# Second-level Strassen-Winograd for two of the last batch's output-projection products, with half-bank eviction and a shorter warm-up

A Trainium2 kernel in Tile, reviewed for correctness before it was run.

## The reference

~~~python
import numpy as np
import jax
import jax.numpy as jnp
def _softmax(x, axis=-1):
    return jax.nn.softmax(x, axis=axis)
def _gelu(x):
    return jax.nn.gelu(x, approximate=True)
def _silu(x):
    return jax.nn.silu(x)
def _sigmoid(x):
    return jax.nn.sigmoid(x)
def _layernorm(x, axis=-1, eps=1e-05):
    m = jnp.mean(x, axis=axis, keepdims=True)
    v = jnp.var(x, axis=axis, keepdims=True)
    return (x - m) / jnp.sqrt(v + eps)
def _scatter_add(tgt, idx, src, axis=0):
    return tgt.at[idx].add(src)
def _segment_sum(src, seg, n):
    return jax.ops.segment_sum(src, seg, n)
kernel_name = 'mk_xattn_seq_d1_seqx_r2_d3dc25'
def setup_inputs(seed: int=0):
    np.random.seed(seed)
    _w = jnp.asarray
    def _rec_inputs():
        import jax
        import jax.numpy as jnp
        _rk = jax.random.key(seed)
        x = -0.0003929 + 0.9999 * jax.random.normal(jax.random.fold_in(_rk, 1), (8, 512, 1024), jnp.float32)
        _lenS = 512 - jax.random.randint(jax.random.fold_in(_rk, 7), (8,), 0, max(1, 512 // 4) + 1, jnp.int32)
        _lenS2 = 512 - jax.random.randint(jax.random.fold_in(_rk, 8), (8,), 0, max(1, 512 // 4) + 1, jnp.int32)
        _ctx_2048P = jax.random.normal(jax.random.fold_in(_rk, 11), (8, 16, 1024), jnp.float32)
        _ctx_2048c = jax.random.dirichlet(jax.random.fold_in(_rk, 511), 0.3 * jnp.ones((16,), jnp.float32), (8, 512))
        _ctx_2048t = jnp.einsum('bsk,bkd->bsd', _ctx_2048c, _ctx_2048P)
        _ctx_2048t = _ctx_2048t * jax.lax.rsqrt(jnp.mean(jnp.square(_ctx_2048t)) + 1e-12) * 0.953939
        ctx_2048 = 2.81802e-05 + 1.00001 * (_ctx_2048t + 0.3 * jax.random.normal(jax.random.fold_in(_rk, 611), (8, 512, 1024), jnp.float32))
        return (x, ctx_2048)
    x, ctx_2048 = _rec_inputs()
    def _L0_xattn_setup():
        import jax, jax.numpy as jnp
        import numpy as np
        B, C1, C2, N = (8, 512, 512, 1024)
        D = C2 // 8
        key = jax.random.key(seed)
        ks = jax.random.split(key, 8)
        s1 = 1.0 / np.sqrt(C1)
        s2 = 1.0 / np.sqrt(C2)
        return {'x1': jax.random.normal(ks[0], (B, C1, N), jnp.float32), 'x2': jax.random.normal(ks[1], (B, C2, N), jnp.float32), 'Wq': jax.random.uniform(ks[2], (D, C1), jnp.float32, -s1, s1), 'bq': jax.random.uniform(ks[3], (D,), jnp.float32, -s1, s1), 'Wk': jax.random.uniform(ks[4], (D, C2), jnp.float32, -s2, s2), 'bk': jax.random.uniform(ks[5], (D,), jnp.float32, -s2, s2), 'Wv': jax.random.uniform(ks[6], (C1, C2), jnp.float32, -s2, s2), 'bv': jax.random.uniform(ks[7], (C1,), jnp.float32, -s2, s2)}
    _L0_xattn_all = _L0_xattn_setup()
    _L0_xattn_in = {k: v for k, v in _L0_xattn_all.items() if k in ('Wq', 'bq', 'Wk', 'bk', 'Wv', 'bv')}
    del _L0_xattn_all
    return {'x': x, 'ctx_2048': ctx_2048, 'L0_xattn_Wq': _L0_xattn_in['Wq'], 'L0_xattn_bq': _L0_xattn_in['bq'], 'L0_xattn_Wk': _L0_xattn_in['Wk'], 'L0_xattn_bk': _L0_xattn_in['bk'], 'L0_xattn_Wv': _L0_xattn_in['Wv'], 'L0_xattn_bv': _L0_xattn_in['bv']}
def reference(x, ctx_2048, L0_xattn_Wq, L0_xattn_bq, L0_xattn_Wk, L0_xattn_bk, L0_xattn_Wv, L0_xattn_bv):
    import jax
    import jax.numpy as jnp
    def _L0_xattn_ref(x1, x2, Wq, bq, Wk, bk, Wv, bv):
        import jax, jax.numpy as jnp
        import numpy as np
        B, C1, C2, N = (8, 512, 512, 1024)
        D = C2 // 8
        q = jnp.einsum('bcn,dc->bnd', x1, Wq) + bq
        k = jnp.einsum('bcn,dc->bdn', x2, Wk) + bk[:, None]
        v = jnp.einsum('bcn,dc->bdn', x2, Wv) + bv[:, None]
        attn = jax.nn.softmax(jnp.einsum('bnd,bdm->bnm', q, k), axis=2)
        attn_out = jnp.einsum('bcm,bnm->bcn', v, attn)
        return attn_out + x1
    x = _L0_xattn_ref(x, ctx_2048, L0_xattn_Wq, L0_xattn_bq, L0_xattn_Wk, L0_xattn_bk, L0_xattn_Wv, L0_xattn_bv)
    return x
_drawn_inputs = setup_inputs
def setup_inputs(seed=0):
    import zlib
    import numpy as np
    out = dict(_drawn_inputs(seed))
    spreads = {}
    factors = {'L0_xattn_bq': 2.746, 'L0_xattn_bk': 8.0}
    for name, (base, spread) in spreads.items():
        noise = np.random.default_rng([zlib.crc32(name.encode()), seed]).standard_normal(out[name].shape)
        drawn = base * np.exp(spread * noise) if base else spread * noise
        out[name] = jnp.asarray(drawn.astype(out[name].dtype))
    for name, factor in factors.items():
        out[name] = (out[name] * factor).astype(out[name].dtype)
    return out
~~~

## The kernel before

This version passed the check below.

~~~python
from contextlib import ExitStack
import concourse.bass as bass
import concourse.tile as tile
from concourse import mybir
from concourse.bass import ts
from concourse.bass_isa import ReduceOp
from concourse._compat import with_exitstack
F32 = mybir.dt.float32
AF = mybir.ActivationFunctionType
ALU = mybir.AluOpType
@with_exitstack
def kernel_body(
    ctx: ExitStack,
    tc: tile.TileContext,
    x1: bass.AP,
    x2: bass.AP,
    x2T: bass.AP,
    wqk: bass.AP,
    bqk: bass.AP,
    wvT: bass.AP,
    bv: bass.AP,
    out: bass.AP,
):
    nc = tc.nc
    P = 128
    B, C, N = x1.shape
    D = wqk.shape[3]
    CT = C // P
    H = 512
    MH = N // P // 2
    WARM = 12
    lo, hi = slice(0, D), slice(D, 2 * D)
    const = ctx.enter_context(tc.tile_pool(name="const", bufs=1))
    sb = ctx.enter_context(tc.tile_pool(name="sb", bufs=1))
    dram = ctx.enter_context(
        tc.tile_pool(name="dram", bufs=2, space=bass.MemoryType.DRAM)
    )
    ps_s = ctx.enter_context(
        tc.tile_pool(name="ps_s", bufs=2, space=bass.MemoryType.PSUM)
    )
    ps_a = ctx.enter_context(
        tc.tile_pool(name="ps_a", bufs=1, space=bass.MemoryType.PSUM)
    )
    wqk_sb = const.tile([P, 2, CT, D], F32, name="wqk_sb")
    bqk_sb = const.tile([P, 2], F32, name="bqk_sb")
    wq_sb, wk_sb = wqk_sb[:, 0], wqk_sb[:, 1]
    bq_sb, bk_sb = bqk_sb[:, 0:1], bqk_sb[:, 1:2]
    bv_sb = const.tile([P, CT], F32, name="bv_sb")
    w = {
        k: const.tile([P, 2, C // 2], F32, name=f"w_{k}")
        for k in ("11", "12", "21", "22", "S1", "S2", "S4")
    }
    def load_values():
        for r in range(2):
            for k in range(2):
                nc.sync.dma_start(w[f"{r + 1}{k + 1}"], wvT[r, k])
    def left_sums(a, *ks):
        for k in ks:
            x, y, op = {
                "S1": ("21", "22", ALU.add),
                "S2": ("11", "S1", ALU.subtract),
                "S3": ("11", "21", ALU.subtract),
                "S4": ("12", "S2", ALU.add),
            }[k]
            nc.vector.tensor_tensor(a["21" if k == "S3" else k], a[x], a[y], op)
            if k == "S3":
                a["S3"] = a["21"]
    class Batch:
        def __init__(self, b):
            self.b = b
            self.a, self.e, self.t, self.y, self.o = {}, {}, {}, {}, {}
            self.mx, self.top, self.den, self.few, self.rden = {}, {}, {}, {}, {}
            self.tmp, self.bank = {}, {}
            self.inner = {}
    def load_x(s, x):
        s.x = sb.tile([P, CT, N], F32, tag="x", name=f"x_{s.b}_{x.tensor.name}")
        for c in range(CT):
            nc.sync.dma_start(s.x[:, c, :], x[s.b, ts(c, P), :])
    def load_a(s, *ks):
        for k in ks:
            s.a[k] = sb.tile(
                [P, MH, C // 2], F32, tag=f"a{k}", name=f"a{k}_{s.b}", bufs=1 + (k[0] == "2")
            )
            nc.sync.dma_start(s.a[k], x2T[s.b, int(k[0]) - 1, int(k[1]) - 1])
    def sum_a(s, *ks):
        for k in ks:
            if k != "S3":
                s.a[k] = sb.tile([P, MH, C // 2], F32, tag=f"a{k}", name=f"a{k}_{s.b}")
        left_sums(s.a, *ks)
    def project(s, nm, w_sb, bank=None):
        if bank:
            ps = ps_a.tile([P, H], F32, tag=bank, name=f"ps_{nm}_{s.b}")
        else:
            ps = ps_s.tile([P, 2, H], F32, tag="sc", name=f"ps_{nm}_{s.b}")[:, 0, :]
        for c in range(CT):
            for h, r in ((0, lo), (1, hi)):
                nc.tensor.matmul(
                    ps[r, :],
                    w_sb[:, c, :],
                    s.x[:, c, ts(h, H)],
                    start=(c == 0),
                    stop=(c == CT - 1),
                )
        return ps
    def queries(s):
        ps = project(s, "q", wq_sb)
        s.q = sb.tile([P, N], F32, tag="q", name=f"q_{s.b}", bufs=2)
        for h, r, o in ((0, lo, hi), (1, hi, lo)):
            nc.scalar.activation(
                s.q[r, ts(h, H)], ps[r, :], AF.Identity, bias=bq_sb[r, :]
            )
        for h, r, o in ((0, lo, hi), (1, hi, lo)):
            nc.scalar.dma_start(s.q[o, ts(h, H)], s.q[r, ts(h, H)])
    def keys(s, bank=None):
        ps = project(s, "k", wk_sb, bank)
        s.k = sb.tile([P, H], F32, tag="k", name=f"k_{s.b}", bufs=2)
        nc.scalar.activation(s.k, ps, AF.Identity, bias=bk_sb)
    def scores(s, h, i, bank=None):
        if i == 0:
            s.e[h] = sb.tile([P, 2, MH, H], F32, tag=f"e{h}", name=f"e_{s.b}_{h}")
        e = s.e[h]
        if bank:
            whole = None
            ps = [
                ps_a.tile([P, H], F32, tag=f"{bank}{g}", name=f"ps_s{bank}{g}_{s.b}_{h}_{i}")
                for g in range(2)
            ]
        else:
            whole = ps_s.tile([P, 2, H], F32, tag="sc", name=f"ps_s_{s.b}_{h}_{i}")
            ps = [whole[:, g, :] for g in range(2)]
        for g, r in ((0, lo), (1, hi)):
            nc.tensor.matmul(
                ps[g], s.k[r, ts(i, P)], s.q[r, ts(h, H)], start=True, stop=True
            )
        def copy():
            if bank:
                for g in range(2):
                    nc.scalar.copy(e[:, g, i, :], ps[g])
            else:
                nc.scalar.copy(e[:, :, i, :], whole)
        copy.ps = ps
        return copy
    def fold(s, h, i, kind, op):
        e = s.e[h]
        if i == 1:
            s.mx[h] = sb.tile([P, 2, H], F32, tag="fold", name=f"{kind}_{s.b}_{h}", bufs=2)
        f = s.mx[h]
        nc.vector.tensor_tensor(f, e[:, :, 0, :] if i == 1 else f, e[:, :, i, :], op)
    def fold_halves(s, h, op):
        f = s.mx[h]
        nc.vector.tensor_tensor(f[:, 0, :], f[:, 0, :], f[:, 1, :], op)
    def highest(s, h, halves=True):
        if halves:
            fold_halves(s, h, ALU.max)
        s.top[h] = sb.tile([P, H], F32, tag="top", name=f"top_{s.b}_{h}", bufs=2)
        nc.gpsimd.partition_all_reduce(s.top[h], s.mx[h][:, 0, :], P, ReduceOp.max)
    def total(s, h):
        fold_halves(s, h, ALU.add)
        s.den[h] = sb.tile([P, H], F32, tag="den", name=f"den_{s.b}_{h}", bufs=2)
        nc.gpsimd.partition_all_reduce(s.den[h], s.mx[h][:, 0, :], P, ReduceOp.add)
        s.few[h] = sb.tile([P, H // P], F32, tag="few", name=f"few_{s.b}_{h}", bufs=2)
        nc.gpsimd.dma_start(
            s.few[h], s.den[h][0:1, :].rearrange("o (p f) -> o p f", p=P)
        )
    def shares(s, h):
        nc.vector.reciprocal(s.few[h], s.few[h])
        row = dram.tile([1, H], F32, tag="row", name=f"row_{s.b}_{h}")
        nc.gpsimd.dma_start(row.rearrange("o (p f) -> (o p) f", p=P), s.few[h])
        s.rden[h] = s.den[h]
        nc.gpsimd.dma_start(s.rden[h], row.broadcast_to([P, H]))
    def first_exponentials(s, g, i):
        e = s.e[0][:, g, i, :]
        nc.vector.tensor_tensor(e, e, s.top[0], ALU.subtract)
        nc.scalar.activation(e, e, AF.Exp)
    def lower(s, h, i):
        e = s.e[h][:, :, i, :]
        top = s.top[h].unsqueeze(1).to_broadcast([P, 2, H])
        nc.vector.tensor_tensor(e, e, top, ALU.subtract)
    def exponential(s, h, i):
        e = s.e[h][:, :, i, :]
        nc.scalar.activation(e, e, AF.Exp)
    def exponentials(s, h, i):
        lower(s, h, i)
        exponential(s, h, i)
    def right_sums(t, k):
        x, y = {"T1": ("12", "11"), "T2": ("T1", "22"), "T3": ("22", "12"), "T4": ("21", "T2")}[k]
        nc.vector.tensor_tensor(t[k], t[x], t[y], ALU.add if k == "T4" else ALU.subtract)
    def open_t(s):
        for n in ("T1", "T2"):
            s.t[n] = sb.tile([P, MH, H], F32, tag=f"e{n}", name=f"e{n}_{s.b}")
        e0, e1 = s.e[0], s.e[1]
        s.t |= {"11": e0[:, 0], "12": e1[:, 0], "21": e0[:, 1], "22": e1[:, 1]}
        s.t["T3"] = s.t["12"]
    def sum_t4(s):
        s.t["T4"] = t4 = sb.tile([P, MH, H], F32, tag="eT4", name=f"eT4_{s.b}")
        if s.b < 2:
            sum_e(s, "T4")
            return
        for i in (0, 2):
            nc.scalar.copy(t4[:, i : i + 2, :], s.t["21"][:, i : i + 2, :])
        for i in (0, 2):
            nc.gpsimd.dma_start(t4[:, i : i + 2, :], s.t["T2"][:, i : i + 2, :], accum_op=ALU.add)
    def sum_e(s, *ks):
        for i in (0, 2):
            part = {n: v[:, i : i + 2, :] for n, v in s.t.items()}
            for k in ks:
                right_sums(part, k)
    def sum_y(s, k):
        if k == "T1":
            for n in ("T1", "T2", "T4"):
                s.y[n] = sb.tile([P, 2, H], F32, tag=f"y{n}", name=f"y{n}_{s.b}")
            s.y["T3"] = s.y["12"]
        right_sums(s.y, k)
    HALVES = left, right = slice(0, H // 2), slice(H // 2, H)
    MULT = {
        1: ("11", "11", "a", True),
        2: ("12", "21", "c", True),
        6: ("S2", "T2", "a", False),
        7: ("S3", "T3", "c", True),
        5: ("S1", "T1", "a", False),
        3: ("S4", "22", "a", False),
        4: ("22", "T4", "c", False),
    }
    def multiply(s, stage, i, left, right, n_k, last=False, hook=None):
        ka, kb, bank, opens = MULT[i]
        for j in range(2):
            if opens:
                s.bank[bank, j] = ps_a.tile(
                    [P, H], F32, tag=f"{bank}{j}", name=f"ps_{stage}{bank}{j}_{s.b}_{i}"
                )
            ps = s.bank[bank, j]
            for n in HALVES if last and j else (slice(0, H),):
                for k in range(n_k):
                    nc.tensor.matmul(
                        ps[:, n],
                        left[ka][:, k, ts(j, P)],
                        right[kb][:, k, n],
                        start=opens and k == 0,
                        stop=i in (2, 3, 4) and k == n_k - 1,
                        skip_group_check=True,
                    )
            if i in (1, 6, 5):
                if j == 0:
                    s.tmp[i] = sb.tile([P, 2, H], F32, tag=f"u{i}", name=f"u{stage}{i}_{s.b}")
                nc.scalar.copy(s.tmp[i][:, j, :], ps)
                if hook and j == 0:
                    hook()
    LEFT = (
        ("S1", "21", "22", ALU.add),
        ("S2", "11", "S1", ALU.subtract),
        ("S3", "11", "21", ALU.subtract),
        ("S4", "12", "S2", ALU.add),
    )
    RIGHT = (
        ("T1", "12", "11", ALU.subtract),
        ("T2", "T1", "22", ALU.subtract),
        ("T3", "22", "12", ALU.subtract),
        ("T4", "21", "T2", ALU.add),
    )
    def inner_left(s, i, x, tag):
        v = {f"{p + 1}{q + 1}": x[:, ts(q, MH // 2), ts(p, P)] for p in range(2) for q in range(2)}
        sums = sb.tile([P, 4, MH // 2, P], F32, tag=tag, name=f"aI{i}_{s.b}")
        for z, (k, x, y, op) in enumerate(LEFT):
            v[k] = sums[:, z]
            nc.vector.tensor_tensor(v[k], v[x], v[y], op)
        s.inner[i] = v
    def inner_right(s, i, x, *tags):
        v = {
            f"{q + 1}{r + 1}": x[:, ts(q, MH // 2), ts(r, H // 2)] for q in range(2) for r in range(2)
        }
        shape = [P, 4 // len(tags), MH // 2, H // 2]
        sums = [sb.tile(shape, F32, tag=t, name=f"eI{i}{t}_{s.b}") for t in tags]
        for z, (k, x, y, op) in enumerate(RIGHT):
            v[k] = sums[z // shape[1]][:, z % shape[1]]
            nc.vector.tensor_tensor(v[k], v[x], v[y], op)
        s.inner[i, "t"] = v
    def inner_product(s, i, z, ps, opens, *copies):
        ka, kb, _, _ = MULT[z]
        for k in range(MH // 2):
            nc.tensor.matmul(
                ps,
                s.inner[i][ka][:, k, :],
                s.inner[i, "t"][kb][:, k, :],
                start=opens and k == 0,
                stop=z in (2, 3, 4) and k == MH // 2 - 1,
                skip_group_check=True,
            )
        for copy in copies:
            nc.scalar.copy(copy, ps)
    def inner_bank(s, i, z):
        return ps_s.tile([P, 2, H], F32, tag="sc", name=f"ps_i{i}{z}_{s.b}")[:, 0, left]
    def multiply_2(s):
        chain = ps_a.tile([P, H // 2], F32, tag="c0", name=f"ps_i20_{s.b}")
        second = ps_a.tile([P, H // 2], F32, tag="c1", name=f"ps_i21_{s.b}")
        third = inner_bank(s, 2, 2)
        uv = sb.tile([P, 4, H // 2], F32, tag="i2", name=f"i2_{s.b}")
        u, v = uv[:, 0:2], uv[:, 2:4]
        for z, ps, opens, *copies in (
            (1, chain, True, v[:, 0, :]),
            (2, second, True),
            (6, chain, False, u[:, 0, :]),
            (7, third, True, v[:, 1, :]),
            (5, chain, False, u[:, 1, :]),
            (4, third, False),
            (3, chain, False),
        ):
            inner_product(s, 2, z, ps, opens, *copies)
        def evict():
            u0, u1 = s.tmp[1][:, 0, :], s.tmp[1][:, 1, :]
            s.y["11"] = y = sb.tile([P, 2, H], F32, tag="y11", name=f"y11_{s.b}")
            for out, x, z in (
                (u0[:, left], u0[:, left], v[:, 0, :]),
                (y[:, 0, left], second, u0[:, left]),
                (u1, u1, u.rearrange("p a n -> p (a n)")),
                (y[:, 1, right], v[:, 1, :], u1[:, right]),
                (y[:, 1, left], third, u1[:, left]),
                (y[:, 0, right], chain, u0[:, right]),
            ):
                nc.vector.tensor_tensor(out, x, z, ALU.add)
        return evict
    def multiply_onto(s, i, d_tag, v_tag, hooks={}):
        bank, opens = MULT[i][2:]
        if opens:
            for j in range(2):
                s.bank[bank, j] = ps_a.tile([P, H], F32, tag=f"{bank}{j}", name=f"ps_y{bank}{j}_{s.b}_{i}")
        b0, b1 = (s.bank[bank, j] for j in range(2))
        chain, third = inner_bank(s, i, 0), inner_bank(s, i, 2)
        d = sb.tile([P, 2, 2, H // 2], F32, tag=d_tag, name=f"d{i}_{s.b}", bufs=1 + (d_tag == "a21"))
        v = sb.tile([P, 2, H], F32, tag=v_tag, name=f"v{i}_{s.b}")[:, 0, left]
        steps = {
            1: (chain, True, d[:, 0, 0, :]),
            7: (third, True, v),
            6: (chain, False, d[:, 1, 0, :]),
            2: (b0[:, left], opens),
            5: (chain, False, d[:, 0, 1, :], d[:, 1, 1, :]),
            4: (b1[:, left], opens),
            3: (b0[:, right], False),
        }
        for z in (1, 2, 7, 6, 4, 5, 3) if opens else (1, 7, 6, 2, 5, 4, 3):
            inner_product(s, i, z, *steps[z])
            if z in hooks:
                hooks[z]()
        def complete():
            both = v.unsqueeze(1).to_broadcast([P, 2, H // 2])
            nc.vector.tensor_tensor(d[:, 1], d[:, 1], both, ALU.add)
        return d.rearrange("p j a n -> p j (a n)"), complete
    def multiply_4(s):
        d, complete = multiply_onto(s, 4, "u5" if s.b < B - 1 else "a21", "r")
        complete()
        for j in range(2):
            u6 = s.tmp[6][:, j, :]
            nc.vector.tensor_tensor(u6, u6, d[:, j, :], ALU.add)
    def multiply_7(s, hooks):
        d, complete = multiply_onto(s, 7, "i2", "y12", hooks)
        def add():
            complete()
            for k in (5, 6):
                nc.vector.tensor_tensor(s.tmp[k], s.tmp[k], d, ALU.add)
        return add
    def multiply_3(s, hooks):
        d, complete = multiply_onto(s, 3, "u1", "r", hooks)
        def evict():
            complete()
            s.y["12"] = y = sb.tile([P, 2, H], F32, tag="y12", name=f"y12_{s.b}")
            for j in (1, 0):
                nc.vector.tensor_tensor(y[:, j, :], s.bank["a", j], d[:, j, :], ALU.add)
        return evict
    RESULT = {"11": ("c", 1), "22": ("c", 5), "12": ("a", None), "21": ("c", 6)}
    def evict_y(s, k, steps=(1, 2)):
        bank, add = RESULT[k]
        rden = s.rden.get(int(k[1]) - 1)
        if 1 in steps:
            s.y[k] = sb.tile([P, 2, H], F32, tag=f"y{k}", name=f"y{k}_{s.b}")
        y = s.y[k]
        alone = 7 in s.inner and add in (5, 6)
        for step in steps:
            for j in range(2):
                if step == 1:
                    ps, n = s.bank[bank, j], left if alone and j else slice(0, H)
                    nc.vector.tensor_tensor(y[:, j, n], ps[:, n], s.tmp[add][:, j, n], ALU.add)
                elif alone and j:
                    for x, n in ((y, left), (s.tmp[add], right)):
                        nc.vector.tensor_tensor(y[:, j, n], x[:, j, n], rden[:, n], ALU.mult)
                else:
                    nc.vector.tensor_tensor(y[:, j, :], y[:, j, :], rden, ALU.mult)
    def evict_o(s, k):
        bank, add = RESULT[k]
        r, h = int(k[0]) - 1, int(k[1]) - 1
        def at(x):
            return x[s.b, 2 * r * P : 2 * (r + 1) * P, ts(h, H)].rearrange("(t p) n -> p t n", p=P)
        def bias(j):
            return bv_sb[:, 2 * r + j : 2 * r + j + 1]
        if s.b == B - 1 and add is None:
            for j, n, engine in (
                (0, slice(0, H), nc.sync), (1, left, nc.scalar), (1, right, nc.sync)
            ):
                o = s.x[:, 2 * r + j, ts(h, H)][:, n]
                nc.vector.scalar_tensor_tensor(
                    o, s.bank[bank, j][:, n], bias(j), o, ALU.add, ALU.add
                )
                engine.dma_start(out[s.b, ts(2 * r + j, P), ts(h, H)][:, n], o)
            return
        if s.b == B - 1:
            o = s.x[:, 2 * r : 2 * r + 2, ts(h, H)]
            for j in range(2):
                nc.vector.scalar_tensor_tensor(
                    o[:, j, :], s.bank[bank, j], bias(j), o[:, j, :], ALU.add, ALU.add
                )
            for j in range(2):
                nc.vector.tensor_tensor(o[:, j, :], o[:, j, :], s.tmp[add][:, j, :], ALU.add)
                nc.sync.dma_start(out[s.b, ts(2 * r + j, P), ts(h, H)], o[:, j, :])
            return
        if add is None:
            o = sb.tile([P, 2, H], F32, tag="r", name=f"r_{s.b}")
            for j in range(2):
                nc.scalar.activation(o[:, j, :], s.bank[bank, j], AF.Identity, bias=bias(j))
        else:
            o = s.tmp[add]
            for j in range(2):
                nc.vector.scalar_tensor_tensor(
                    o[:, j, :], s.bank[bank, j], bias(j), o[:, j, :], ALU.add, ALU.add
                )
        nc.gpsimd.dma_start(o, at(x1), accum_op=ALU.add)
        nc.sync.dma_start(at(out), o)
    def add_tile(s, h, i):
        nc.gpsimd.dma_start(s.mx[h], s.e[h][:, :, i, :], accum_op=ALU.add)
    def copy_first(s, h):
        s.mx[h] = sb.tile([P, 2, H], F32, tag="fold", name=f"sum_{s.b}_{h}", bufs=2)
        nc.scalar.copy(s.mx[h], s.e[h][:, :, 0, :])
    def start_sum(s, h):
        copy_first(s, h)
        for i in range(1, MH if s.b > 1 else 2):
            add_tile(s, h, i)
    def sums(s, h):
        for i in range(1, MH):
            fold(s, h, i, "sum", ALU.add)
        total(s, h)
    def head_queries(s, x_sb, h, bank=None):
        if bank:
            ps = ps_a.tile([P, H], F32, tag=bank, name=f"ps_q_{s.b}_{h}")
        else:
            ps = ps_s.tile([P, 2, H], F32, tag="sc", name=f"ps_q_{s.b}_{h}")[:, 0, :]
        def add(*tiles):
            for c in tiles:
                for r in (lo, hi):
                    nc.tensor.matmul(
                        ps[r, :], wq_sb[:, c, :], x_sb[:, c, ts(h, H)], start=(c == 0), stop=(c == CT - 1)
                    )
            if c == CT - 1:
                nc.scalar.activation(s.q[:, ts(h, H)], ps, AF.Identity, bias=bq_sb)
        return add
    def head_keys(s, n, bank):
        ps = ps_a.tile([P, H], F32, tag=bank, name=f"ps_k{bank}_{s.b}")
        def add(*tiles):
            for c in tiles:
                for h, r in ((0, lo), (1, hi)):
                    nc.tensor.matmul(
                        ps[r, n], wk_sb[:, c, :], s.x[:, c, ts(h, H)][:, n], start=(c == 0), stop=(c == CT - 1)
                    )
            if c == CT - 1:
                nc.scalar.activation(s.k[:, n], ps[:, n], AF.Identity, bias=bk_sb)
        return add
    def head(s):
        s.q = sb.tile([P, N], F32, tag="q", name=f"q_{s.b}", bufs=2)
        s.k = sb.tile([P, H], F32, tag="k", name=f"k_{s.b}", bufs=2)
        x1_sb = sb.tile([P, CT, N], F32, tag="x", name="x1_head")
        x2_sb = sb.tile([P, 2, MH, H], F32, tag="e1", name="x2_head")
        s.x = x2_sb.rearrange("p a (b t) n -> p (a b) (t n)", t=2)
        def load_x1(c, h):
            nc.sync.dma_start(
                x1_sb[:, c : c + 2, ts(h, H)],
                x1[s.b, c * P : (c + 2) * P, ts(h, H)].rearrange("(t p) n -> p t n", p=P),
            )
        nc.gpsimd.dma_start(bqk_sb, bqk)
        nc.gpsimd.dma_start(bv_sb, bv)
        nc.scalar.dma_start(wqk_sb, wqk)
        warm = const.tile([P, P], F32, name="warm")
        nc.vector.memset(warm, 0.0)
        ps = ps_a.tile([P, H], F32, tag="a0", name="ps_warm")
        for _ in range(WARM):
            nc.tensor.matmul(ps[:, 0:P], warm, warm, start=True, stop=True)
        load_x1(0, 0)
        load_x1(2, 0)
        for n in HALVES:
            for c in range(CT):
                to, of = (
                    x.rearrange("p (h n) -> p h n", h=2)[:, :, n]
                    for x in (s.x[:, c, :], x2[s.b, ts(c, P), :])
                )
                nc.sync.dma_start(to, of)
        nc.scalar.activation(warm[:, 0:1], warm[:, 0:1], AF.Exp)
        load_x1(0, 1)
        load_x1(2, 1)
        load_a(s, "21", "22", "11", "12")
        load_values()
        tiles = range(CT)
        head_queries(s, x1_sb, 0, "c1")(*tiles)
        head_keys(s, left, "c0")(*tiles)
        more_keys = head_keys(s, right, "a0")
        more_keys(0)
        s.mx[0] = f = sb.tile([P, 2, H], F32, tag="fold", name=f"max_{s.b}_0", bufs=2)
        copies = [scores(s, 0, i) for i in range(2)]
        for g in range(2):
            nc.scalar.copy(s.e[0][:, g, 0, :], copies[0].ps[g])
            nc.vector.tensor_tensor(f[:, g, :], s.e[0][:, g, 0, :], copies[1].ps[g], ALU.max)
        fold_halves(s, 0, ALU.max)
        more_keys(*tiles[1:])
        copies[1]()
        more_queries = head_queries(s, x1_sb, 1)
        more_queries(0)
        for i, bank in ((2, "a"), (3, "c")):
            copy = scores(s, 0, i, bank)
            for g in range(2):
                nc.vector.tensor_tensor(f[:, 0, :], f[:, 0, :], copy.ps[g], ALU.max)
            copy()
        highest(s, 0, halves=False)
        sum_a(s, "S1", "S2")
        more_queries(*tiles[1:])
        load_x(states[1], x1)
        copies = [scores(s, 1, 0), scores(s, 1, 1), scores(s, 1, 2, "c")]
        for g in range(2):
            for i in range(MH):
                first_exponentials(s, g, i)
        for copy in copies:
            copy()
        fold(s, 0, 1, "sum", ALU.add)
        fold(s, 0, 2, "sum", ALU.add)
        fold(s, 1, 1, "max", ALU.max)
        fold(s, 0, 3, "sum", ALU.add)
    def head_second(s, n):
        scores(s, 1, 3)()
        for i in range(2, MH):
            fold(s, 1, i, "max", ALU.max)
        queries(n)
        load_x(n, x2)
        highest(s, 1)
        sum_a(s, "S3", "S4")
        for i in range(MH):
            exponentials(s, 1, i)
    def scores_and(n, h, bank, project):
        for i in range(MH):
            scores(n, h, i, bank if i == 2 else None)()
        project()
    def nothing():
        pass
    def period(s, n, nn, nnn):
        seven = 2 <= s.b < B - 2 or n is None
        def first(i, hook=None):
            multiply(s, "y", i, s.a, s.t, MH, hook=hook)
        def second(i):
            multiply(s, "o", i, w, s.y, 2, n is None and i == 3)
        open_t(s)
        if n is None:
            load_x(s, x1)
        first(1)
        if s.b == 0:
            head_second(s, n)
        sum_e(s, "T1", "T2")
        if s.b < 2:
            total(s, 0)
        else:
            shares(s, 0)
        if n:
            load_a(n, "11")
        if s.b == 0:
            first(2)
            evict_y(s, "11", (1,))
            keys(n)
            load_x(nn, x1)
            sum_t4(s)
            sums(s, 1)
            shares(s, 0)
        else:
            evict = multiply_2(s)
            sums(s, 1)
            evict()
            if s.b == 1:
                shares(s, 0)
            sum_t4(s)
            sum_a(s, "S4")
        sum_e(s, "T3")
        if n:
            load_a(n, "21", "22")
        first(6)
        if s.b == 1:
            inner_right(s, 4, s.t["T4"], "eT2")
        if s.b:
            inner_left(s, 3, s.a["S4"], "aI3")
        if s.b > 1 and not seven:
            inner_left(s, 4, s.a["22"], "a12")
        if seven:
            inner_left(s, 7, s.a["S3"], "yT4")
            inner_right(s, 7, s.t["T3"], "yT1", "yT2")
        def add_exponential(i):
            exponential(n, 0, i)
            add_tile(n, 0, i)
        def next_queries():
            queries(nn)
            load_x(nn, x2)
        def next_keys():
            keys(nn)
            if nnn:
                load_x(nnn, x1)
        if n:
            scores_and(n, 0, "c", next_queries if nn else nothing)
            for i in range(1, MH):
                fold(n, 0, i, "max", ALU.max)
            highest(n, 0)
        if s.b == 0:
            inner_left(s, 4, s.a["22"], "a12")
            inner_right(s, 4, s.t["T4"], "eT2")
            inner_left(s, 3, s.a["S4"], "aI3")
        shares(s, 1)
        if seven:
            hooks = [{}, {}]
            if n:
                for i in range(MH):
                    lower(n, 0, i)
                hooks = [
                    {
                        1: lambda: copy_first(n, 0),
                        6: lambda: add_exponential(1),
                        5: lambda: add_exponential(2),
                    },
                    {6: lambda: add_exponential(3)},
                ]
            first(5, (lambda: exponential(n, 0, 0)) if n else None)
            inner_right(s, 3, s.t["22"], "eT1")
            inner_left(s, 4, s.a["22"], "a12")
            add_7 = multiply_7(s, hooks[0])
            add_7()
            evict_3 = multiply_3(s, hooks[1])
            evict_y(s, "22", (1,))
            if n:
                evict_3()
            inner_right(s, 4, s.t["T4"], "eT2")
            if not n:
                evict_3()
        else:
            first(5)
            if s.b == 0:
                inner_right(s, 3, s.t["22"], "eT1")
                for i in range(MH):
                    lower(n, 0, i)
            else:
                for i in range(MH):
                    exponentials(n, 0, i)
                start_sum(n, 0)
                inner_right(s, 3, s.t["22"], "eT1")
            first(7)
            if s.b > 1:
                inner_right(s, 4, s.t["T4"], "eT2")
            evict_3 = multiply_3(s, {})
            if s.b:
                evict_y(s, "22", (1,))
                evict_3()
            else:
                evict_3()
                evict_y(s, "22", (1,))
        for k in ("11", "12", "22"):
            evict_y(s, k, (2,))
        if s.b == 1:
            inner_left(s, 4, s.a["22"], "a12")
        if n:
            scores_and(n, 1, "a", nothing)
            if s.b == 0:
                exponential(n, 0, 0)
            if nn:
                next_keys()
        sum_y(s, "T1")
        sum_y(s, "T2")
        if n:
            if s.b == 0:
                left_sums(w, "S1", "S2")
            for i in range(1, MH):
                fold(n, 1, i, "max", ALU.max)
            highest(n, 1)
        multiply_4(s)
        if s.b == 0:
            for i in range(1, MH):
                exponential(n, 0, i)
            start_sum(n, 0)
        if n:
            load_a(n, "12")
        evict_y(s, "21")
        if s.b and n:
            total(n, 0)
        second(1)
        if s.b == 0:
            left_sums(w, "S3", "S4")
        sum_y(s, "T3")
        sum_y(s, "T4")
        second(6)
        if nn:
            exponentials(n, 1, 0)
            exponentials(n, 1, 1)
        second(2)
        evict_o(s, "11")
        if n and not nn:
            exponentials(n, 1, 0)
            exponentials(n, 1, 1)
        if s.b == 0:
            add_tile(n, 0, 2)
        second(5)
        if n:
            exponentials(n, 1, 2)
            exponentials(n, 1, 3)
        second(7)
        if s.b and n:
            sum_a(n, "S1", "S2")
        evict_o(s, "22")
        if n:
            if s.b == 0:
                add_tile(n, 0, 3)
                sum_a(n, "S1", "S2")
            sum_a(n, "S3")
            inner_left(n, 2, n.a["12"], "aS4")
            inner_right(n, 2, n.e[0][:, 1], "eT4")
            second(3)
            evict_o(s, "12")
            second(4)
            evict_o(s, "21")
        else:
            second(4)
            evict_o(s, "21")
            second(3)
            evict_o(s, "12")
    states = [Batch(b) for b in range(B)] + [None, None, None]
    with tc.manual_schedule():
        head(states[0])
        for b in range(B):
            period(*states[b : b + 4])
_OUT = (8, 512, 1024)
def kernel(x, ctx_2048, L0_xattn_Wq, L0_xattn_bq, L0_xattn_Wk, L0_xattn_bk, L0_xattn_Wv, L0_xattn_bv):
    import numpy as _np
    import concourse.bacc as _bacc
    import concourse.tile as _tile
    from concourse.bass_utils import run_bass_kernel_spmd as _run
    laid = {
        "x1": _np.asarray(x),
        "x2": _np.asarray(ctx_2048),
        "x2T": _np.asarray(ctx_2048).reshape(8, 2, 256, 2, 4, 128).transpose(0, 1, 3, 5, 4, 2),
        "wqk": _np.stack([_np.asarray(L0_xattn_Wq), _np.asarray(L0_xattn_Wk)]).reshape(2, 64, 4, 128).transpose(3, 0, 2, 1),
        "bqk": _np.stack([_np.asarray(L0_xattn_bq), _np.asarray(L0_xattn_bk)] * 2).reshape(2, 2, 64).transpose(0, 2, 1).reshape(128, 2),
        "wvT": _np.asarray(L0_xattn_Wv).reshape(2, 256, 2, 2, 128).transpose(0, 2, 4, 3, 1),
        "bv": _np.asarray(L0_xattn_bv).reshape(-1, 128).T,
    }
    nc = _bacc.Bacc("TRN2", target_bir_lowering=False, num_devices=1)
    arrays, args = {}, []
    for name, a in laid.items():
        a = _np.ascontiguousarray(a)
        arrays[f"in_{name}_dram"] = a
        args.append(nc.dram_tensor(f"in_{name}_dram", a.shape, mybir.dt.from_np(a.dtype), kind="ExternalInput").ap())
    args.append(nc.dram_tensor("out_0_dram", _OUT, F32, kind="ExternalOutput").ap())
    with _tile.TileContext(nc) as tc:
        kernel_body(tc, *args)
    r = _run(nc, [arrays], core_ids=[0])
    return r.results[0]["out_0_dram"]
~~~

## The change

In the last batch there is no following batch to overlap with, so tensor-engine time at the tail is exposed. The change splits output products 7 and 4 once more by Strassen-Winograd, as is already done for the attention products. The inner helpers now take their block count from the operand's shape, so they accept the two-block weights as well as the four-block attention operands. The new operand sums and results live in slots the last batch no longer needs, the last batch's eviction handles the quarter of the result that never enters PSUM, and the warm-up loop drops from 12 to 10 matmuls.

~~~diff
--- before.py
+++ after.py
@@ -27,9 +27,9 @@
     D = wqk.shape[3]
     CT = C // P
     H = 512
     MH = N // P // 2
-    WARM = 12
+    WARM = 10
     lo, hi = slice(0, D), slice(D, 2 * D)
     const = ctx.enter_context(tc.tile_pool(name="const", bufs=1))
     sb = ctx.enter_context(tc.tile_pool(name="sb", bufs=1))
     dram = ctx.enter_context(
@@ -257,33 +257,36 @@
         ("T3", "22", "12", ALU.subtract),
         ("T4", "21", "T2", ALU.add),
     )
     def inner_left(s, i, x, tag):
-        v = {f"{p + 1}{q + 1}": x[:, ts(q, MH // 2), ts(p, P)] for p in range(2) for q in range(2)}
+        m = x.shape[1] // 2
+        v = {f"{p + 1}{q + 1}": x[:, ts(q, m), ts(p, P)] for p in range(2) for q in range(2)}
         sums = sb.tile([P, 4, MH // 2, P], F32, tag=tag, name=f"aI{i}_{s.b}")
         for z, (k, x, y, op) in enumerate(LEFT):
-            v[k] = sums[:, z]
+            v[k] = sums[:, z, 0:m]
             nc.vector.tensor_tensor(v[k], v[x], v[y], op)
         s.inner[i] = v
     def inner_right(s, i, x, *tags):
+        m = x.shape[1] // 2
         v = {
-            f"{q + 1}{r + 1}": x[:, ts(q, MH // 2), ts(r, H // 2)] for q in range(2) for r in range(2)
+            f"{q + 1}{r + 1}": x[:, ts(q, m), ts(r, H // 2)] for q in range(2) for r in range(2)
         }
-        shape = [P, 4 // len(tags), MH // 2, H // 2]
+        shape = [P, 4 // len(tags), m, H // 2]
         sums = [sb.tile(shape, F32, tag=t, name=f"eI{i}{t}_{s.b}") for t in tags]
         for z, (k, x, y, op) in enumerate(RIGHT):
             v[k] = sums[z // shape[1]][:, z % shape[1]]
             nc.vector.tensor_tensor(v[k], v[x], v[y], op)
         s.inner[i, "t"] = v
     def inner_product(s, i, z, ps, opens, *copies):
         ka, kb, _, _ = MULT[z]
-        for k in range(MH // 2):
+        x, y = s.inner[i][ka], s.inner[i, "t"][kb]
+        for k in range(x.shape[1]):
             nc.tensor.matmul(
                 ps,
-                s.inner[i][ka][:, k, :],
-                s.inner[i, "t"][kb][:, k, :],
+                x[:, k, :],
+                y[:, k, :],
                 start=opens and k == 0,
-                stop=z in (2, 3, 4) and k == MH // 2 - 1,
+                stop=z in (2, 3, 4) and k == x.shape[1] - 1,
                 skip_group_check=True,
             )
         for copy in copies:
             nc.scalar.copy(copy, ps)
@@ -318,9 +321,9 @@
             ):
                 nc.vector.tensor_tensor(out, x, z, ALU.add)
         return evict
     def multiply_onto(s, i, d_tag, v_tag, hooks={}):
-        bank, opens = MULT[i][2:]
+        bank, opens = MULT[i % 10][2:]
         if opens:
             for j in range(2):
                 s.bank[bank, j] = ps_a.tile([P, H], F32, tag=f"{bank}{j}", name=f"ps_y{bank}{j}_{s.b}_{i}")
         b0, b1 = (s.bank[bank, j] for j in range(2))
@@ -335,9 +338,14 @@
             5: (chain, False, d[:, 0, 1, :], d[:, 1, 1, :]),
             4: (b1[:, left], opens),
             3: (b0[:, right], False),
         }
-        for z in (1, 2, 7, 6, 4, 5, 3) if opens else (1, 7, 6, 2, 5, 4, 3):
+        order = {
+            7: (1, 2, 7, 6, 4, 5, 3),
+            17: (1, 2, 7, 6, 4, 3, 5),
+            14: (1, 7, 2, 6, 4, 3, 5),
+        }
+        for z in order.get(i, (1, 7, 6, 2, 5, 4, 3)):
             inner_product(s, i, z, *steps[z])
             if z in hooks:
                 hooks[z]()
         def complete():
@@ -356,8 +364,17 @@
             complete()
             for k in (5, 6):
                 nc.vector.tensor_tensor(s.tmp[k], s.tmp[k], d, ALU.add)
         return add
+    def multiply_17(s):
+        d, complete = multiply_onto(s, 17, "aS4", "i2")
+        complete()
+        for k in (5, 6):
+            nc.vector.tensor_tensor(s.tmp[k], s.tmp[k], d, ALU.add)
+    def multiply_14(s):
+        d, complete = multiply_onto(s, 14, "aI3", "a12")
+        complete()
+        nc.vector.tensor_tensor(s.tmp[6], s.tmp[6], d, ALU.add)
     def multiply_3(s, hooks):
         d, complete = multiply_onto(s, 3, "u1", "r", hooks)
         def evict():
             complete()
@@ -400,15 +417,21 @@
                 )
                 engine.dma_start(out[s.b, ts(2 * r + j, P), ts(h, H)][:, n], o)
             return
         if s.b == B - 1:
-            o = s.x[:, 2 * r : 2 * r + 2, ts(h, H)]
-            for j in range(2):
+            o, u = s.x[:, 2 * r : 2 * r + 2, ts(h, H)], s.tmp[add]
+            whole = slice(0, H)
+            parts = [(0, whole), (1, whole if add == 1 else left)]
+            for j, n in parts:
                 nc.vector.scalar_tensor_tensor(
-                    o[:, j, :], s.bank[bank, j], bias(j), o[:, j, :], ALU.add, ALU.add
+                    o[:, j, n], s.bank[bank, j][:, n], bias(j), o[:, j, n], ALU.add, ALU.add
                 )
-            for j in range(2):
-                nc.vector.tensor_tensor(o[:, j, :], o[:, j, :], s.tmp[add][:, j, :], ALU.add)
+            if add != 1:
+                nc.vector.scalar_tensor_tensor(
+                    o[:, 1, right], u[:, 1, right], bias(1), o[:, 1, right], ALU.add, ALU.add
+                )
+            for j, n in parts:
+                nc.vector.tensor_tensor(o[:, j, n], o[:, j, n], u[:, j, n], ALU.add)
                 nc.sync.dma_start(out[s.b, ts(2 * r + j, P), ts(h, H)], o[:, j, :])
             return
         if add is None:
             o = sb.tile([P, 2, H], F32, tag="r", name=f"r_{s.b}")
@@ -626,8 +649,11 @@
                 ]
             first(5, (lambda: exponential(n, 0, 0)) if n else None)
             inner_right(s, 3, s.t["22"], "eT1")
             inner_left(s, 4, s.a["22"], "a12")
+            if not n:
+                inner_left(s, 17, w["S3"], "aS1")
+                inner_left(s, 14, w["22"], "aS2")
             add_7 = multiply_7(s, hooks[0])
             add_7()
             evict_3 = multiply_3(s, hooks[1])
             evict_y(s, "22", (1,))
@@ -688,9 +714,13 @@
         second(1)
         if s.b == 0:
             left_sums(w, "S3", "S4")
         sum_y(s, "T3")
+        if not n:
+            inner_right(s, 17, s.y["T3"], "a11")
         sum_y(s, "T4")
+        if not n:
+            inner_right(s, 14, s.y["T4"], "eT1")
         second(6)
         if nn:
             exponentials(n, 1, 0)
             exponentials(n, 1, 1)
@@ -704,9 +734,12 @@
         second(5)
         if n:
             exponentials(n, 1, 2)
             exponentials(n, 1, 3)
-        second(7)
+        if n:
+            second(7)
+        else:
+            multiply_17(s)
         if s.b and n:
             sum_a(n, "S1", "S2")
         evict_o(s, "22")
         if n:
@@ -720,9 +753,9 @@
             evict_o(s, "12")
             second(4)
             evict_o(s, "21")
         else:
-            second(4)
+            multiply_14(s)
             evict_o(s, "21")
             second(3)
             evict_o(s, "12")
     states = [Batch(b) for b in range(B)] + [None, None, None]
~~~

## The check

The check is the build for the chip, then a run in the instruction-level simulator with its race detector on. The run must end, and the outputs must be finite and agree with the reference within bounds. The ways it can end:

A. it passes
B. a data race: two accesses to the same memory (SBUF, PSUM or DRAM) that nothing orders, a PSUM bank conflict among them
C. a semaphore race: a wait that different increments can meet, or an increment or clear that is not ordered with a wait and can change what the wait sees
D. deadlock or hang: instructions wait on each other for ever, whether the build finds the cycle, the simulator stops, or the run times out
E. NaN or inf turns up in an output or on the way
F. wrong values: finite, but they differ from the reference by more than the check allows
G. a read of memory that was never written or still holds another tile's data, or an access out of bounds
H. the build refuses the kernel: no space, an operand or instruction that the hardware rules do not allow, or a check of the builder such as low-precision accumulation
I. the chip stops the program with an error

## The review, before the run

**Scope.** `multiply_17` and `multiply_14` run only when `n` is None, which is `s.b == 7`. Apart from the shorter warm-up in the head, earlier batches see only the generalised helpers. Their operands have `shape[1] == 4`, so `m == 2`, and `sums[:, z, 0:m]` and the k loop match the old code. `order.get(i, ...)` keeps the old sequences for 7, 4 and 3, and `MULT[i % 10]` maps 17 to 7 and 14 to 4.

**Slots used again (least trusted).** All eight tags have one buffer, so it is enough that the old tile's last access precedes the new first write in program order:
- `aS1`: `a["S1"]` is last read by `first(5)`; `inner_left(s, 17, ...)` follows.
- `aS2`: `a["S2"]` is last read by `sum_a(s, "S4")` and `first(6)`; both are earlier.
- `a11`: `first(1)` and the S2/S3 sums are done, and no later `load_a` runs.
- `eT1`: the sums for inner 3 are consumed by `multiply_3`, before `inner_right(s, 14, ...)`.
- `aS4`: `a["S4"]` is last read as slices in `multiply_3`; `d17` comes later.
- `i2`: `d7` is consumed by `add_7()`; `v17` comes later.
- `aI3`: consumed by `multiply_3`; `d14` comes later.
- `a12`: the sums for inner 4 are consumed by `multiply_4`; `v14` comes later.

Every release points forward in program order, so no cycle over slots forms. Each new tile is 4096 bytes per partition: 4·2·128·4, 4·1·256·4, 2·2·256·4 or 2·512·4. That fits the 4096-byte tags and the 8192-byte `eT1`. Names such as `d17_7`, `eI14eT1_7` and `ps_i170_7` are unique.

**Shapes.** `w["S3"]` is `[P, 2, 256]`, set at batch 0 by `left_sums(w, "S3", "S4")` as an alias of `w["21"]`. With `m == 1`, its blocks are `[P, 1, 128]` and the right blocks `[P, 1, 256]`. Sums and outputs match, and `x[:, k, :]` runs once. The reused loop names `x, y` are harmless because `v` and `m` are already built.

**PSUM.** `ps_a` holds four banks and `ps_s` two tiles of two banks, eight in all. For 17, order `(1, 2, 7, 6, 4, 3, 5)` opens b0 at z=2 with start, so z=3 finds clear bits in the right half and overwrites. This is the rule in the Trainium skill's "PSUM — Partial Sum Buffer". z=4 opens b1. For 14, z=2, 4 and 3 accumulate on columns that 17 wrote. The chain runs 1, 6, 5 in both orders, each copied before the next write. The vector reads in `evict_o(s, "22")` precede 14's writes to the same tiles, and the framework's tracking orders them.

**The unwritten quarter.** `b1[:, right]` is never written. `evict_o` reads `s.bank[bank, j][:, n]` with `n = left` for j=1 unless `add == 1`. The right half is formed from `u[:, 1, right]`, bias and x1, and is not added again in the second loop. The output DMA follows both halves. For "11", `second(2)` fills whole banks and both parts are whole.

**Algebra.** d holds M1 and U4 for row 0. For row 1 it holds U2+M7 and U4+M7 after `complete()`. b0 left adds M2, b0 right M3 and b1 left M4. Product 7 belongs to C22 (`tmp[5]`) and C21 (`tmp[6]`), and `multiply_17` adds d to both. Product 4 belongs to C21 only, and `multiply_14` adds to `tmp[6]`. Every part of d and the part of v in use are written before they are read.

**Operands.** `inner_right(s, 17, ...)` follows `sum_y(s, "T3")`, and 14 follows T4. Neither is overwritten later, and no product needs the raw `y["12"]`.

**Numerics and engines.** One more fp32 Winograd level on a 256-deep product costs little. The new `scalar_tensor_tensor` takes SBUF inputs that all start at partition 0. The warm-up result is never read.

Chances: A 93, B 1, C 0.5, D 1.5, E 0.5, F 1.5, G 1, H 1, I 0.

Forecast: A

## The result

The version passed the check.

## An earlier try

An earlier version of this change read memory that it had not written, or went out of bounds:

~~~text
RuntimeError: Attempt to read data for psum tensor ps_yc1_7_17_3434 (id: 245) accessed memory that's potentially conflicting with
  - ps_oc1_7_2_3417 (line 228, id: 243)
~~~

From that version to this one:

~~~diff
--- before.py
+++ after.py
@@ -420,12 +420,12 @@
         if s.b == B - 1:
             o, u = s.x[:, 2 * r : 2 * r + 2, ts(h, H)], s.tmp[add]
             whole = slice(0, H)
-            parts = [(0, whole), (1, left if k == "22" else whole)]
+            parts = [(0, whole), (1, whole if add == 1 else left)]
             for j, n in parts:
                 nc.vector.scalar_tensor_tensor(
                     o[:, j, n], s.bank[bank, j][:, n], bias(j), o[:, j, n], ALU.add, ALU.add
                 )
-            if k == "22":
+            if add != 1:
                 nc.vector.scalar_tensor_tensor(
                     o[:, 1, right], u[:, 1, right], bias(1), o[:, 1, right], ALU.add, ALU.add
                 )
~~~

## Which parts matter

Each of these was run through the same check:

- the change without its part at lines 31 to 264 (from `WARM = 12`) of the kernel before: was refused by the build ("IndexError: For AP AP { tensor: Py(0x7f5e1e9f9bc0), offset: Int(0), ap: BoxedI64Pairs([[512, 128], [256, 2], [1, 256]]), const_val: None, runtime_checks: RuntimeChecks(None), dep_tracking_offset: None }, index DynSlice(start=2, size=2, step=1), with start_max=2, for dimension 1 is out of range [0, 2). This range may be overly conservative - you can refine it with nc.s_assert_within/ge/le() /   line 788, in kernel: kernel_body(tc, *args) /   line 764, in kernel_body: period(*states[b : b + 4])")
- the change without its part at lines 268 to 285 (from `v = {`) of the kernel before: was refused by the build ("IndexError: For AP AP { tensor: Py(0x7f32d796f880), offset: Int(0), ap: BoxedI64Pairs([[1024, 128], [512, 2], [1, 512]]), const_val: None, runtime_checks: RuntimeChecks(None), dep_tracking_offset: None }, index DynSlice(start=2, size=2, step=1), with start_max=2, for dimension 1 is out of range [0, 2). This range may be overly conservative - you can refine it with nc.s_assert_within/ge/le() /   line 787, in kernel: kernel_body(tc, *args) /   line 763, in kernel_body: period(*states[b : b + 4])")

## Why

**The quarter that never enters PSUM.** This place decides the case, and the earlier try shows it. The steps in `multiply_onto` write `b0[:, left]` (z=2), `b0[:, right]` (z=3) and `b1[:, left]` (z=4). No step writes `b1[:, right]`. Its value lies only in `d[:, 1]` and reaches the output through `s.tmp[5]` or `s.tmp[6]`.

`multiply_17` opens the two `c` banks as new tiles, and `multiply_14` adds to the same tiles. So both "22" (`add` 5) and "21" (`add` 6) meet the hole in `c1`. The final line covers both:

`parts = [(0, whole), (1, whole if add == 1 else left)]`

The earlier try tested `k == "22"`. For "21" it then read the whole of bank `c1`, whose right half still belonged to `ps_oc1_7_2`, the tile of `second(2)`. The simulator refused exactly that read on `ps_yc1_7_17`. The two versions differ only in these two conditions. Result "11" may read whole banks, since `second(2)` still fills them.

The right half is then built once, from `u[:, 1, right]`, `bias(1)` and x1. The last loop runs over `parts`, so it does not add that half again. The output DMA of row 1 comes after both halves in code order.

**Block counts.** `w["S3"]`, `w["22"]`, `y["T3"]` and `y["T4"]` have two blocks where the attention operands have four. `m = x.shape[1] // 2` gives 1 for them. With the part holding the `inner_left` change left out, the build refused an operand with the step and count `[256, 2]`, two blocks of 256 as in the weights. With the part holding the `inner_right` and `inner_product` changes left out, it refused an operand with the step and count `[512, 2]`, two blocks of 512 as in `y`. Both asked for `start=2, size=2`, which is the second `ts(q, MH // 2)`.

The sums tile in `inner_left` keeps two blocks per sum, and only block 0 is written when `m` is 1. `v[k] = sums[:, z, 0:m]` and `range(x.shape[1])` keep the unwritten block from being read.

**Start flags.** Product 17 opens `b0` at z=2 and reaches z=3 later in the order `(1, 2, 7, 6, 4, 3, 5)`. The start at z=2 clears the bits of the whole bank, so z=3 overwrites the right half without its own start. With z=3 ahead of z=2, z=3 would not find the bits cleared, and that start would then clear the bits of z=3's columns (not run). Product 14 has `opens` False, so it adds where 17 wrote.

**Chain.** `chain` is copied after z=1, 6 and 5, and both new orders keep that sequence. `complete()` comes after all of these copies and after the copy of z=7.

**Slots.** Each new tile takes a tag whose earlier tile is last read further up. For example, `first(5)` reads `a["S1"]` before `inner_left(s, 17, w["S3"], "aS1")`. `multiply_3` finishes with `aS4`, `aI3` and `eT1` before the later tiles take them. The pass agrees, but no run moves one of these calls.

**Not settled.** Nothing isolates `WARM = 10`, the choice of tags or the order of the inner products. No timing and no error size is shown, so neither a gain in speed nor the margin left by the extra Winograd level is known.

## On a chip

The simulator pass does not show that 10 warm-up matmuls suffice, or that the tail is faster: the Trainium skill's "TensorE: Matmul & The Clock Gate" ties the clock to a free-running activity window and not to a number of matmuls. That bears on speed, since the code never reads the warm-up result. How the chip's matmul rounding acts on the extra fp32 sums and differences is not settled by anything shown.

## The review in hindsight

The forecast was right. The step that decided it is the paragraph on the unwritten quarter. It found that `b1[:, right]` is never written, and checked that `evict_o` uses `left` for j=1 unless `add == 1`, which covers "22" and "21" together. The earlier try failed at exactly this place, on "21".

One real flaw is the ranking. The review gave the heading "least trusted" to slot reuse, where its own list closed every case by code order. The failures shown lie elsewhere: in the eviction's choice of columns, and in the block counts, which the review treated under scope and shapes. No run shown isolates the slots. It also did not say that `inner_left` leaves half of its sums tile unwritten when `m` is 1. The lines `v[k] = sums[:, z, 0:m]` and `for k in range(x.shape[1])` together keep that half from being read.

## What to carry to other kernels

When a product stops writing part of a PSUM tile, list every later read of that bank, including reads after a second product has accumulated into the same tile. Make the condition follow which columns the products in that bank have written since it was opened, not one result's name: a guard for "22" alone left "21" reading another tile's bytes. When a helper is reused on operands of another size, take every slice and loop bound from the operand's shape; here the old constant in the block slices of either helper was refused at build.
